# A change to a kernel

A Trainium2 kernel in Tile. Each change is traced through the code before it is run; then its result is given, and at the end why.

## The inputs

From the reference program:

~~~python
kernel_name = 'mk_seq_preln_d2_jaxref_r4_0e266a'
~~~

The reference program's inputs, by name, type and shape:

~~~text
L0_attn_x: float32 [1, 4096, 256]
L0_attn_Wk: float32 [64, 256]
L0_attn_Wv: float32 [64, 256]
L0_attn_Wq: float32 [64, 256]
L0_attn_fast_alpha: float32 []
L0_attn_slow_alpha: float32 []
L0_attn_nm_w1: float32 [128, 64]
L0_attn_nm_b1: float32 [128]
L0_attn_nm_w2: float32 [64, 128]
L0_attn_nm_b2: float32 [64]
L0_attn_ir_w1: float32 [64, 256]
L0_attn_ir_b1: float32 [64]
L0_attn_ir_w2: float32 [1, 64]
L0_attn_ir_b2: float32 [1]
L0_attn_pw: float32 [3, 256]
L0_attn_Wo: float32 [256, 64]
L0_attn_norm_w: float32 [64]
L0_ffn_w_router: float32 [256, 8]
L0_ffn_w1: float32 [8, 256, 1024]
L0_ffn_b1: float32 [8, 1024]
L0_ffn_w2: float32 [8, 1024, 256]
L0_ffn_b2: float32 [8, 256]
L1_attn_time_decay: float32 [256]
L1_attn_time_first: float32 [256]
L1_attn_W_tm: float32 [256, 768]
L1_attn_g1: float32 [256]
L1_attn_b1: float32 [256]
L1_attn_tmk: float32 [1, 1, 256]
L1_attn_tmv: float32 [1, 1, 256]
L1_attn_tmr: float32 [1, 1, 256]
L1_attn_W_cm: float32 [256, 1024]
L1_attn_W_cp: float32 [1024, 256]
L1_attn_g2: float32 [256]
L1_attn_b2: float32 [256]
L1_attn_cmk: float32 [1, 1, 256]
L1_attn_cmr: float32 [1, 1, 256]
L1_ffn_w1_w: float32 [1024, 256]
L1_ffn_w1_s: float32 [1024]
L1_ffn_w2_w: float32 [1024, 256]
L1_ffn_w2_s: float32 [1024]
L1_ffn_h1_w: float32 [1024, 1024]
L1_ffn_h1_s: float32 [1024]
L1_ffn_h2_w: float32 [1024, 1024]
L1_ffn_h2_s: float32 [1024]
L1_ffn_w3_w: float32 [256, 1024]
L1_ffn_w3_s: float32 [256]
~~~

## The kernel

This version passes the check below. Parts that the changes do not touch are left out, as marked.

~~~python
from contextlib import ExitStack
import concourse.bass as bass
import concourse.tile as tile
from concourse import mybir
from concourse.masks import make_identity
from concourse._compat import with_exitstack
F32 = mybir.dt.float32
I32 = mybir.dt.int32
F32R = mybir.dt.float32r
AF = mybir.ActivationFunctionType
ALU = mybir.AluOpType
AX = mybir.AxisListType
P = 128
S = 4096
D = 256
DS = 64
FF = 1024
NE = 8
TB = 512
NB = S // TB
NT = TB // P
PJ = 3 * DS + 3
SL = 256
NSLOT = 2 * S // SL + NE - 1
# ... lines 25 to 39 left out
def mk_seq_kernel(ctx: ExitStack, tc: tile.TileContext, a: dict, out: bass.AP):
    nc = tc.nc
    const = ctx.enter_context(tc.tile_pool(name="const", bufs=1))
    ps = ctx.enter_context(tc.tile_pool(name="ps", bufs=1, space=bass.MemoryType.PSUM))
    def psa(shape, name):
        return ps.tile(shape, F32, tag="a", name=name, bufs=3)
    def psb(shape, name):
        return ps.tile(shape, F32, tag="b", name=name, bufs=3)
    def psc(shape, name):
        return ps.tile(shape, F32, tag="c", name=name, bufs=1)
# ... lines 50 to 54 left out
    dram = ctx.enter_context(tc.tile_pool(name="dram", bufs=1, space=bass.MemoryType.DRAM))
    moe_c = ctx.enter_context(tc.tile_pool(name="moe_c", bufs=1))
    ctx_a = ExitStack()
    ac = ctx_a.enter_context(tc.tile_pool(name="ac", bufs=1))
    X = []
# ... lines 60 to 112 left out
    def bcast(ap, shape):
        return ap.to_broadcast(shape)
    class Plan:
        def __init__(self, steps=()):
            self.steps = list(steps)
        def at(self, time, rank, step):
            self.steps.append((time, rank, len(self.steps), step))
        def run(self):
            for _, _, _, step in sorted(self.steps, key=lambda s: s[:3]):
                step()
    MIX, OUT, FEED, REST = range(4)
# ... lines 124 to 138 left out
    def to_features(src, nt, evac, nm):
        for c in range(2):
            pt = psa([P, nt * P], f"{nm}_pt{c}")
# ... lines 142 to 148 left out
    xe_d = dram.tile([NE * S, D], F32, name="xe_d")
    ys_d = dram.tile([NE * S, D], F32, name="ys_d")
    NF = FF // P
    a1 = ctx_a.enter_context(tc.tile_pool(name="a1", bufs=1))
    a2 = ctx_a.enter_context(tc.tile_pool(name="a2", bufs=2))
# ... lines 154 to 164 left out
    with tc.tile_pool(name="pow", bufs=1) as tmp:
# ... lines 166 to 170 left out
        first = tmp.tile([P, P + 1], F32, name="first")
        nc.gpsimd.memset(first, 0.0)
        nc.gpsimd.memset(first[:, 0:1], 1.0)
        for f in range(2):
            half = slice(f * DS, (f + 1) * DS)
# ... lines 176 to 194 left out
    me = moe_stack.enter_context(tc.tile_pool(name="me", bufs=1, side="right"))
    before = ac.tile([P, NE, NE], F32, name="before")
# ... lines 197 to 218 left out
    run = ac.tile([P, NE], F32, name="run")
# ... lines 220 to 233 left out
    sid = ac.tile([P, NSLOT], F32, name="sid")
    nc.gpsimd.iota(
        sid, pattern=[[1, NSLOT]], base=0, channel_multiplier=0, allow_small_or_imprecise_dtypes=True
    )
    slots = ac.tile([P, NSLOT], F32, name="slots")
# ... lines 239 to 242 left out
    NFULL, FULL = 4, NB - 4
# ... lines 244 to 258 left out
        base=0, channel_multiplier=-1,
    )
    NS2 = SL // P
# ... lines 262 to 268 left out
    plan = Plan()
# ... lines 270 to 286 left out
    def flipped(z, c, nm):
        pt = z["pt"] = psb([P, TB], f"{nm}_pt{c}")
# ... lines 289 to 292 left out
    def project(b):
# ... lines 294 to 304 left out
        def flip(c):
            flipped(y, c, f"xnT_{b}")
        def keep(c):
# ... lines 308 to 339 left out
            y["ph"] = psb([P, TB], f"ph_{b}")
            nc.tensor.matmul(y["ph"], w_nm1, y["vh"], start=True, stop=True)
# ... lines 342 to 448 left out
    def factors(b, i):
# ... lines 450 to 452 left out
        def flip():
# ... lines 454 to 459 left out
        def keep():
# ... lines 461 to 481 left out
            y["pt"] = psb([P, 2, P], f"pt{j}_{t_}")
            for f in range(2):
                nc.tensor.transpose(y["pt"][:, f, :], y["L"][:, f, 0, :], ident)
# ... lines 485 to 574 left out
    def finish(b):
# ... lines 576 to 606 left out
        def neural():
            ns = z["ns"] = a2.tile([DS, TB], F32, tag="ns", name=f"ns_{b}")
            last = memory["ns"]
# ... lines 610 to 631 left out
            on = y["on"] = a1.tile([P, NT, DS], F32, tag="on", name=f"on_{b}")
# ... lines 633 to 640 left out
            nc.vector.tensor_reduce(rm, y["on"], AX.X, ALU.add)
# ... lines 642 to 662 left out
        def add_out(g):
            nc.vector.tensor_tensor(
                X[b][:, 2 * g : 2 * g + 2, :], X[b][:, 2 * g : 2 * g + 2, :], y["px"], ALU.add
            )
        for t, rank, fn in (
            (56, REST, errors), (56.5, REST, offsets), (57, REST, squares), (57.5, REST, scaled),
            (59.5, REST, surprise), (61.5, REST, spread), (60.5, REST, reads), (61.5, REST, reads2),
            (63, MIX, flip_u), (63.5, REST, updates),
            (65, REST, neural), (68, MIX, flip_n), (68.5, REST, add_neural), (70, REST, squares_o),
            (71, REST, roots_o), (73, REST, norm_o), (75, MIX, flip_o), (75.5, REST, keep_o),
            (77, MIX, lambda: out_(0)), (77.5, REST, lambda: add_out(0)),
            (78, MIX, lambda: out_(1)), (78.5, REST, lambda: add_out(1)),
        ):
            plan.at(4 * PACE * b + t, rank, fn)
    def route(b):
        y = {}
        bs = slice(b * NT, (b + 1) * NT)
        sh = [P, NT, NE, NE]
        def mom(i):
            moments(b, y, "ln1", i)
            if i == 3:
                nc.sync.dma_start(
                    out=x1_d[b * TB : (b + 1) * TB, :].rearrange("(i p) d -> p i d", p=P), in_=X[b]
# ... lines 686 to 693 left out
        def flip(c):
            flipped(y, c, f"xr_{b}")
        def keep(c):
            if c == 0:
                y["xT"] = a1.tile([P, 2, TB], F32, tag="xnT", name=f"xrT_{b}")
            nc.scalar.copy(y["xT"][:, c, :], y["pt"])
        def logits():
            y["pl"] = psb([P, NT, NE], f"pl_{b}")
            for i in range(NT):
                for c in range(2):
                    nc.tensor.matmul(
                        y["pl"][:, i, :], y["xT"][:, c, i * P : (i + 1) * P], w_rt[:, c, :],
                        start=(c == 0), stop=(c == 1),
                    )
        def below():
            mx = a2.tile([P, NT], F32, tag="mx", name=f"rmx_{b}")
            nc.vector.tensor_reduce(mx, y["pl"], AX.X, ALU.max)
            y["pr"] = a2.tile([P, NT, NE], F32, tag="rp", name=f"rp_{b}")
            nc.vector.tensor_tensor(
                y["pr"], y["pl"], bcast(mx.unsqueeze(2), [P, NT, NE]), ALU.subtract
# ... lines 714 to 716 left out
        def probs():
            pr = y["pr"]
            sm = a2.tile([P, NT], F32, tag="sm", name=f"rs_{b}")
            nc.vector.tensor_reduce(sm, pr, AX.X, ALU.add)
            nc.vector.reciprocal(sm, sm)
            nc.vector.tensor_tensor(pr, pr, bcast(sm.unsqueeze(2), [P, NT, NE]), ALU.mult)
            y["pj"], y["pi"] = bcast(pr.unsqueeze(2), sh), bcast(pr.unsqueeze(3), sh)
        def equal():
            y["eq"] = a1.tile(sh, F32, tag="eq", name=f"eq_{b}")
            nc.vector.tensor_tensor(y["eq"], y["pj"], y["pi"], ALU.is_equal)
            nc.vector.tensor_tensor(y["eq"], y["eq"], bcast(before.unsqueeze(1), sh), ALU.mult)
        def ranks():
            gt = a1.tile(sh, F32, tag="gt", name=f"gt_{b}")
            nc.vector.tensor_tensor(gt, y["pj"], y["pi"], ALU.is_gt)
            nc.vector.tensor_tensor(gt, gt, y["eq"], ALU.add)
            y["rk"] = a2.tile([P, NT, NE], F32, tag="rk", name=f"rk_{b}")
            nc.vector.tensor_reduce(y["rk"], gt, AX.X, ALU.add)
        def chosen():
            y["mask"] = a2.tile([P, NT, NE], F32, tag="mask", name=f"mask_{b}")
            nc.vector.tensor_scalar(y["mask"], y["rk"], 1.5, None, ALU.is_lt)
            for q in range(2):
                nc.vector.tensor_scalar(sel[:, q, bs, :], y["rk"], float(q), None, ALU.is_equal)
# ... lines 739 to 745 left out
        def places():
            pc = y["pc"]
            pos = a2.tile([P, NT, NE], F32, tag="pos", name=f"pos_{b}")
            for i in range(NT):
                nc.vector.tensor_tensor(pos[:, i, :], pc[:, 0, i, :], run, ALU.add)
                nc.vector.tensor_tensor(run, pc[:, 1, i, :], run, ALU.add)
            sp = a2.tile([P, 2, NT, NE], F32, tag="sp", name=f"sp_{b}")
            nc.vector.tensor_tensor(
                sp, sel[:, :, bs, :], bcast(pos.unsqueeze(1), [P, 2, NT, NE]), ALU.mult
            )
            nc.vector.tensor_reduce(place[:, :, bs], sp, AX.X, ALU.add)
            nc.vector.tensor_copy(placei[:, :, bs], place[:, :, bs])
        def firsts():
            y["sc"] = a2.tile([P, 2, NT], F32, tag="sc", name=f"sc_{b}")
            nc.vector.tensor_scalar(y["sc"], place[:, :, bs], 1.0 / SL, None, ALU.mult)
            si = a2.tile([P, 2, NT], I32, tag="si", name=f"si_{b}")
# ... lines 762 to 773 left out
            after = a2.tile([P, 2 * NT], F32, tag="after", name=f"after_{b}")
# ... lines 775 to 782 left out
        def entries():
            sn = [P, NSLOT, 2 * NT]
            y["en"] = a1.tile(sn, F32, tag="en", name=f"en_{b}")
            nc.vector.tensor_tensor(
                y["en"], bcast(y["nr"].unsqueeze(1), sn), bcast(sid.unsqueeze(2), sn), ALU.is_equal
            )
            nc.vector.tensor_tensor(
                y["en"], y["en"],
                bcast(y["sf"].rearrange("p q i -> p (q i)").unsqueeze(1), sn), ALU.mult,
            )
        def table():
            es = a2.tile([P, NSLOT], F32, tag="es", name=f"es_{b}")
            nc.vector.tensor_reduce(es, y["en"], AX.X, ALU.add)
            nc.vector.tensor_tensor(slots, slots, es, ALU.add)
        def sends(q):
            for i in range(NT):
                t = b * NT + i
                send(
                    nc.gpsimd.indirect_dma_start(
                        out=xe_d,
                        out_offset=bass.IndirectOffsetOnAxis(ap=placei[:, q, t : t + 1], axis=0),
# ... lines 804 to 806 left out
        def gates():
            sg = a2.tile([P, 2, NT, NE], F32, tag="sp", name=f"sg_{b}")
            nc.vector.tensor_tensor(
                sg, sel[:, :, bs, :], bcast(y["pr"].unsqueeze(1), [P, 2, NT, NE]), ALU.mult
            )
            nc.vector.tensor_reduce(gate[:, :, bs], sg, AX.X, ALU.add)
        for t, rank, fn in (
            *((i / 2, REST, lambda i=i: mom(i)) for i in range(NT)), (1.5, REST, roots),
            *((3.5 + i / 2, REST, lambda i=i: norm(i)) for i in range(NT)),
            (6, MIX, lambda: flip(0)), (6.5, REST, lambda: keep(0)),
            (7, MIX, lambda: flip(1)), (7.5, REST, lambda: keep(1)),
            (9, MIX, logits), (9.5, REST, below), (12, REST, exps), (14, REST, probs),
            (15, REST, equal), (16, REST, ranks), (17, REST, chosen), (19, MIX, counts),
            (19.5, REST, places), (20.5, REST, lambda: sends(0)), (21.5, REST, lambda: sends(1)),
            (20.5, REST, firsts), (22, MIX, count_firsts), (22.5, REST, numbers), (23.5, REST, entries),
# ... lines 822 to 824 left out
    def full_slots():
        y = {}
        def pick():
            sh, n = [P, NFULL, NE * NFULL], NE * NFULL
            full = a1.tile([P, NE, NFULL], F32, tag="full", name="full")
            nc.vector.tensor_tensor(full, bcast(run.unsqueeze(2), [P, NE, NFULL]), offs, ALU.subtract)
            nc.vector.tensor_scalar(full, full, float(SL), None, ALU.is_ge)
            full = full.rearrange("p e j -> p (e j)")
            rank = a1.tile([P, n], F32, tag="frank", name="frank")
            nc.vector.tensor_tensor_scan(rank, ones[:, :n], full, 0.0, ALU.mult, ALU.add)
            nc.vector.tensor_tensor(rank, rank, full, ALU.mult)
            at = a1.tile(sh, F32, tag="fat", name="fat")
            nc.vector.tensor_tensor(
                at, bcast(rank.unsqueeze(1), sh), bcast(sid[:, 1 : NFULL + 1].unsqueeze(2), sh),
                ALU.is_equal,
            )
            nc.vector.tensor_tensor(
                at, at, bcast(offs.rearrange("p e j -> p (e j)").unsqueeze(1), sh), ALU.mult
            )
            y["off"] = a1.tile([P, NFULL], F32, tag="foff", name="foff")
            nc.vector.tensor_reduce(y["off"], at, AX.X, ALU.add)
            nc.vector.tensor_copy(offk, y["off"][0:1, :])
            ge = a1.tile([1, NFULL, NE], F32, tag="fge", name="fge")
            nc.vector.tensor_tensor(
                ge, bcast(y["off"][0:1].unsqueeze(2), [1, NFULL, NE]),
                bcast(ebase[0:1].unsqueeze(1), [1, NFULL, NE]), ALU.is_ge,
            )
            es = a1.tile([1, NFULL], F32, tag="fes", name="fes")
            nc.vector.tensor_reduce(es, ge, AX.X, ALU.add)
            nc.vector.tensor_scalar(expk, es, -1.0, None, ALU.add)
        def turn():
            y["pB"] = psb([NSLOT, 1], "pfB")
            nc.tensor.matmul(y["pB"], slots, ones[:, 0:1], start=True, stop=True)
        def marks():
            y["B"] = a1.tile([NSLOT, 1], F32, tag="fB", name="fB")
            nc.vector.tensor_copy(y["B"], y["pB"])
            eq = a1.tile([NSLOT, NFULL], F32, tag="feq", name="feq")
            nc.vector.tensor_scalar(eq, y["off"][:NSLOT, :], y["B"], None, ALU.is_equal)
            y["m"] = a1.tile([NSLOT, 1], F32, tag="fm", name="fm")
            nc.vector.tensor_reduce(y["m"], eq, AX.X, ALU.add)
# ... lines 865 to 867 left out
        def without():
            nr = a1.tile([NSLOT, 1], F32, tag="fnr", name="fnr")
            nc.vector.scalar_tensor_tensor(nr, y["m"], float(2 * NSLOT), y["pc"], ALU.mult, ALU.add)
            nc.vector.tensor_tensor(nr, own_sid[:NSLOT], nr, ALU.subtract)
            nc.vector.tensor_scalar(slots, slots, 0.0, None, ALU.mult)
            nc.vector.tensor_scalar(
                slots[:NSLOT, :], sid[:NSLOT, :], nr, y["B"], ALU.is_equal, ALU.mult
            )
            n = a1.tile([P, 1], F32, tag="fn", name="fn")
            nc.vector.tensor_scalar(n, started["n"], -float(NFULL), None, ALU.add)
            started["n"] = n
        for t, rank, fn in (
            (25.2, REST, pick), (25.3, MIX, turn), (26, REST, marks), (26.5, MIX, before_),
# ... lines 881 to 883 left out
    def gelu(out, x, bias):
        nc.scalar.activation(out, x, AF.Gelu_apprx_tanh, bias=bias)
    def full_slot(k, ups, downs):
        z = {}
        def tokens():
            z["e"] = nc.values_load(expk[0:1, k : k + 1], engines=[on.SP], min_val=0, max_val=NE - 1)
            z["row"] = nc.values_load(
                offk[0:1, k : k + 1], engines=[on.SP], min_val=0, max_val=NE * S - SL
            )
            if k < 2:
                if k == 0:
                    early["xg"] = a1.tile([P, NT, D], F32, tag="xn", name="xg_f")
                z["xg"] = early["xg"][:, NS2 * k : NS2 * (k + 1), :]
            else:
                z["xg"] = a1.tile([P, NS2, D], F32, tag=("vh", "hn")[k - 2], name=f"xg_f{k}")
            nc.sync.dma_start(
                out=z["xg"], in_=xe_d[bass.ds(z["row"], SL), :].rearrange("(i p) d -> p i d", p=P)
            )
        def fetch():
            z["w1"] = a2.tile([P, 2, FF], F32, tag="LY0", name=f"w1_f{k}")
            nc.sync.dma_start(
                out=z["w1"], in_=a["w1"][bass.ds(z["e"], 1)].rearrange("e (c p) h -> p (e c) h", p=P)
            )
            z["b1"] = me.tile([P, NF], F32, tag="b1", name=f"b1_f{k}", bufs=2)
            nc.sync.dma_start(out=z["b1"], in_=a["vecs"][:, bass.ds(z["e"] * NF + OB1, NF)])
            z["b2"] = me.tile([P, D], F32, tag="b2", name=f"b2_f{k}", bufs=2)
            nc.sync.dma_start(
                out=z["b2"], in_=a["b2"][bass.ds(z["e"], 1), :].to_broadcast([P, D])
            )
        def fetch2():
            z["w2"] = a2.tile([P, NF, D], F32, tag="LY0", name=f"w2_f{k}")
            nc.sync.dma_start(
                out=z["w2"],
                in_=a["w2"][bass.ds(z["e"], 1)].rearrange("e (c p) n -> p (e c) n", p=P),
            )
        def flip():
            z["pt"] = psa([P, 2, SL], f"pxg_f{k}")
            for c in range(2):
                for i in range(NS2):
                    nc.tensor.transpose(
                        z["pt"][:, c, i * P : (i + 1) * P], z["xg"][:, i, c * P : (c + 1) * P], ident
                    )
        def keep():
            z["xT"] = me.tile([P, 2, SL], F32, tag="xT", name=f"xgT_f{k}")
            nc.vector.tensor_copy(z["xT"], z["pt"])
        def up(h):
            z["ph", h] = psa([P, SL], f"peh_f{k}_{h}")
            for c in range(2):
                nc.tensor.matmul(
                    z["ph", h], z["w1"][:, c, h * P : (h + 1) * P], z["xT"][:, c, :],
                    start=(c == 0), stop=(c == 1),
                )
        def keep_up(h):
            if h == 0:
                z["hT"] = me.tile([P, NF, SL], F32, tag="hT", name=f"hT_f{k}")
            gelu(z["hT"][:, h, :], z["ph", h], z["b1"][:, h : h + 1])
        def down(i, q):
            if q == 0:
                z["px"] = psa([P, D], f"peo_f{k}_{i}")
            for h in (2 * q, 2 * q + 1):
                nc.tensor.matmul(
                    z["px"], z["hT"][:, h, i * P : (i + 1) * P], z["w2"][:, h, :],
                    start=(h == 0), stop=(h == NF - 1),
                )
        def add(i):
            if i == 0:
                z["y"] = me.tile([P, NS2, D], F32, tag="y", name=f"y_f{k}", bufs=2)
            nc.vector.tensor_tensor(z["y"][:, i, :], z["px"], z["b2"], ALU.add)
        def store():
            nc.sync.dma_start(
                out=ys_d[bass.ds(z["row"], SL), :].rearrange("(i p) d -> p i d", p=P), in_=z["y"]
            )
        plan.at(FULL_AT, REST, tokens)
        if k == 0:
            plan.at(FULL_AT + 0.1, REST, fetch)
            plan.at(FULL_AT + 0.2, REST, fetch2)
        plan.at(ups[0] - 2, MIX, flip)
        plan.at(ups[0] - 1.5, OUT, keep)
        du, dd = (ups[1] - ups[0]) / NF, (downs[1] - downs[0]) / NF
        for h in range(NF):
            plan.at(ups[0] + du * h, FEED, lambda h=h: up(h))
            plan.at(ups[0] + du * (h + 1), OUT, lambda h=h: keep_up(h))
        for i in range(NS2):
            for q in range(NF // 2):
                plan.at(downs[0] + dd * (4 * i + q), FEED, lambda i=i, q=q: down(i, q))
            plan.at(downs[0] + dd * (4 * i + 4), OUT, lambda i=i: add(i))
        plan.at(downs[1] + 0.1, REST, store)
        return fetch, fetch2
# ... lines 972 to 978 stand in the diff
        off = a1.tile([1, NREST], F32, tag="toff", name="off")
        nc.vector.tensor_copy(off, po)
        nc.vector.tensor_copy(t["off"], off)
        sn = [1, NREST, NE]
        ge = a1.tile(sn, F32, tag="tge", name="ge")
        nc.vector.tensor_tensor(
            ge, bcast(off.unsqueeze(2), sn), bcast(ebase[0:1].unsqueeze(1), sn), ALU.is_ge
        )
# ... lines 987 to 997 stand in the diff
    at = (
        ((END - 25, END - 17), (END - 17, END - 5)), ((END - 5, END + 3), (END + 3, END + 12.5)),
        ((END + 13, END + 21), (END + 21, END + 29)), ((END + 29, END + 37), (END + 37, END + 45)),
    )
    plan.at(END + 25.5, REST, table_end)
    loads = [full_slot(k, *at[k]) for k in range(NFULL)]
    for k in range(1, NFULL):
        plan.at(at[k - 1][0][1] + 0.1, REST, loads[k][0])
        plan.at(at[k - 1][1][1] + 0.2, REST, loads[k][1])
    for b in range(NB):
        project(b)
        for i in range(NT):
            factors(b, i)
        finish(b)
        route(b)
    with tc.manual_schedule(engines={on.PE, on.Activation, on.DVE, on.SP}):
        plan.run()
    expi, offi, counti = early["exp"], early["off"], early["n"]
# ... lines 1016 to 1018 left out
    mw = moe_stack.enter_context(tc.tile_pool(name="mw", bufs=2, side="right", reuse_waits="tile"))
    mt = moe_stack.enter_context(tc.tile_pool(name="mt", bufs=2, side="right", reuse_waits="tile"))
# ... lines 1021 to 1025 left out
    flag = moe_c.tile([P, 1], F32, name="flag")
    flagi = moe_c.tile([1, 1], I32, name="flagi")
    FFP = [(nm, src, j, CH // n, n) for nm, src, k, n in FFW for j in range(0, k, CH // n)]
    odd = mt.tile([P, len(FFP)], F32, name="odd", bufs=1)
    def ff_check(plan, time, q):
# ... lines 1031 to 1037 left out
        def differences():
# ... lines 1039 to 1041 left out
            nc.vector.tensor_reduce(
                odd[:, q : q + 1], z["t"].rearrange("p c n -> p (c n)"), AX.X, ALU.max
            )
        for k, step in ((0, load), (11, differences)):
            plan.at(time + k, REST, step)
    def ff_flag():
        nc.vector.tensor_reduce(flag, odd, AX.X, ALU.max)
        pfl = psc([1, P], "pfl")
        nc.tensor.transpose(pfl, flag, ident)
        nc.vector.tensor_reduce(flag[0:1, :], pfl, AX.X, ALU.max)
        nc.vector.tensor_copy(flagi, flag[0:1, :])
    w_tm = rw.tile([P, 2, 3 * D], F32, name="w_tm")
    w_cm = rw.tile([P, 2, FF], F32, name="w_cm")
# ... lines 1055 to 1081 stand in the diff
                    out=z["w1"], in_=a["w1"][bass.ds(e, 1)].rearrange("e (c p) h -> p (e c) h", p=P)
                )
                z["b1"] = mw.tile([P, NF], F32, tag="b1", name=f"b1_{s}", bufs=3)
                nc.sync.dma_start(out=z["b1"], in_=a["vecs"][:, bass.ds(e * NF + OB1, NF)])
                z["e"] = e
                z["b2"] = mw.tile([P, D], F32, tag="b2", name=f"b2_{s}", bufs=3)
                nc.sync.dma_start(out=z["b2"], in_=a["b2"][bass.ds(e, 1), :].to_broadcast([P, D]))
            def fetch2():
                z["w2"] = mw.tile([P, NF, D], F32, tag="w2", name=f"w2_{s}")
                nc.sync.dma_start(
                    out=z["w2"],
                    in_=a["w2"][bass.ds(z["e"], 1)].rearrange("e (c p) n -> p (e c) n", p=P),
                )
# ... lines 1095 to 1119 stand in the diff
                for h in (2 * k, 2 * k + 1):
                    nc.tensor.matmul(
                        z["px"], z["hT"][:, h, i * P : (i + 1) * P], z["w2"][:, h, :],
                        start=(h == 0), stop=(h == NF - 1),
                    )
            def add(i):
                if i == 0:
                    z["y"] = mt.tile([P, NS2, D], F32, tag="y", name=f"y_{s}")
# ... lines 1128 to 1154 stand in the diff
                lambda w=w, nm=nm: nc.sync.dma_start(
                    out=w, in_=a[nm].rearrange("(c p) n -> p c n", p=P)
                ),
            )
        for q in range(len(FFP)):
            ff_check(plan, 12 * q, q)
        plan.at(12 * len(FFP) + 4, REST, ff_flag)
        return plan
    def other_slots(s):
# ... lines 1164 to 1170 stand in the diff
    NI = TC // P
    mhalf = moe_c.tile([P, 2, NI], F32, name="mhalf")
    nc.gpsimd.memset(mhalf, -0.5)
    def root_of(rs, var):
        nc.vector.tensor_scalar(rs, var, LN_EPS, None, ALU.add)
        nc.gpsimd.tensor_tensor(rs, rs, mhalf[:, 0, :], ALU.pow)
    def half_tanh(x):
        nc.scalar.activation(x, x, AF.Tanh, scale=0.5)
    def tokens(d, n):
        return d[n * TC : (n + 1) * TC, :].rearrange("(i p) d -> p i d", p=P)
    TURN = 22
    WHEN = dict(
        load=2, gathers=(-2, -1, 0, 1), combine=12, moments=13, roots=13, norm_a=14, norm_i=14,
# ... lines 1184 to 1189 left out
        up=(57, 58, 60, 61), share_r=60, gate_r=61, down=(66, 67, 68, 69), gated_c=69, total_c=71,
        flip_out=73, result_c=74, done=75,
    )
    def mixing(own, plan):
# ... lines 1194 to 1196 left out
        at = plan.at
# ... lines 1198 to 1223 left out
        def flipped(src, nm):
            pt = psb([P, 2, TC], nm)
            for c in range(2):
                for i in range(NI):
                    nc.tensor.transpose(
                        pt[:, c, i * P : (i + 1) * P], src[:, i, c * P : (c + 1) * P], ident
                    )
            return pt
        def fetch(n):
# ... lines 1233 to 1239 left out
            def gather(q, i):
# ... lines 1241 to 1243 left out
                nc.gpsimd.indirect_dma_start(
                    out=z["yg"][:, q, i, :], out_offset=None, in_=ys_d,
                    in_offset=bass.IndirectOffsetOnAxis(ap=placei[:, q, t : t + 1], axis=0),
# ... lines 1247 to 1252 left out
        def time_mix(n):
# ... lines 1254 to 1288 left out
            def keep_i():
                xiT = z["xiT"] = c2.tile([P, 2, TC], F32, tag="fT", name=f"xiT_{n}")
                for c in range(2):
                    nc.scalar.activation(
                        xiT[:, c, :], z["pi"][:, c, :], AF.Identity, scale=col("g1", c),
                        bias=col("b1", c),
# ... lines 1295 to 1318 left out
            for rank, step in (
                (REST, combine), (REST, moments), (REST, roots), (REST, norm_a), (MIX, flip_a),
                (REST, keep_a), (REST, norm_i), (MIX, flip_i), (REST, keep_i),
            ):
                at(base + WHEN[step.__name__], rank, step)
            for j in range(3):
                at(base + WHEN["project"][j], MIX, lambda j=j: project(j))
                at(base + WHEN["share"][j], REST, lambda j=j: share(j))
                at(base + WHEN["mix"][j], REST, lambda j=j: mix(j))
        def wkv(n):
# ... lines 1329 to 1337 left out
            def keep(nm, y):
                nc.vector.tensor_copy(carry[nm], y[:, :, -1:])
            def maxima():
                m = with_last("wm", "m")
                for h in range(2):
                    nc.vector.tensor_tensor_scan(
                        m[:, h, 1:], bcast(col("wd", h), [P, TC]), z["kvr", 0][:, h, :],
                        carry["m"][:, h, :], ALU.add, ALU.max,
                    )
                keep("m", m)
# ... lines 1348 to 1360 left out
            def sums():
# ... lines 1362 to 1367 left out
                keep("s", s_)
            def logs():
                nc.scalar.activation(z["eb"], z["s"], AF.Ln, bias=eps8)
            def differences():
                bb = with_last("wa", "bb")
                nc.vector.tensor_tensor(bb[:, :, 1:], z["m"][:, :, 1:], z["eb"], ALU.add)
                keep("bb", bb)
# ... lines 1375 to 1402 left out
            def state():
# ... lines 1404 to 1409 left out
                keep("aa", aa)
# ... lines 1411 to 1431 left out
            for rank, step in (
                (REST, maxima), (REST, steps), (REST, decays), (REST, sums), (MIX, logs),
                (REST, differences), (REST, sides), (REST, weights), (REST, gates), (REST, values),
                (REST, state), (REST, total), (REST, divide), (REST, gated), (REST, result),
            ):
                at(base + WHEN[step.__name__], rank, step)
            for q in range(4):
                at(base + WHEN["invert"][q], REST, lambda q=q: invert(q))
        def channel_mix(n, turn):
# ... lines 1441 to 1461 left out
            def flip():
                z["pc"] = flipped(z["xn"], f"xcT_{n}")
            def keep():
# ... lines 1465 to 1479 left out
            def up(g, h):
                pk = z["pk", g, h] = psb([P, 2, TC], f"pcm_{n}_{g}_{h}")
                for u in range(2):
                    j = 4 * g + 2 * u + h
                    for c in range(2):
                        nc.tensor.matmul(
                            pk[:, u, :], w_cm[:, c, j * P : (j + 1) * P], z["xnT"][:, c, :],
                            start=(c == 0), stop=(c == 1),
                        )
            def mix(g, h):
                nc.vector.scalar_tensor_tensor(
                    z["k2"][:, g, h], z["pk", g, h], col("cmk", h),
                    bcast(z["xk"][:, h : h + 1, :], [P, 2, TC]), ALU.mult, ALU.add,
# ... lines 1493 to 1505 left out
            def down(c, half):
                if c == 0 and half == 0:
                    z["pv"] = psc([P, 2, TC], f"pcp_{n}")
                for q in range(NF // 2):
                    g, h, u = half, q // 2, q % 2
                    j = 4 * g + 2 * u + h
                    nc.tensor.matmul(
                        z["pv"][:, c, :], w_cp[:, j, c * P : (c + 1) * P], z["k2"][:, g, h, u, :],
                        start=(half == 0 and q == 0), stop=(half == 1 and q == NF // 2 - 1),
# ... lines 1515 to 1523 left out
                z["py"] = psb([P, NI, D], f"py_{n}")
# ... lines 1525 to 1532 left out
            for rank, name, step in (
                (MIX, "flip_back", flip_back), (REST, "moments_c", moments), (REST, "roots_c", roots),
                (REST, "norm_c", norm), (MIX, "flip_c", flip), (REST, "keep_c", keep),
                (REST, "shares", shares), (REST, "share_r", share_r), (OUT, "gate_r", gate_r),
                (REST, "gated_c", gated), (REST, "total_c", total), (MIX, "flip_out", flip_out),
                (REST, "result_c", result),
            ):
                at(base + WHEN[name], rank, step)
            for (g, h), t in zip(((0, 0), (0, 1), (1, 0), (1, 1)), WHEN["up"]):
                at(base + t, MIX, lambda g=g, h=h: up(g, h))
                for q, step in ((1, mix), (2, relu), (2, square)):
                    at(base + t + q, REST, lambda step=step, g=g, h=h: step(g, h))
            for (c, half), t in zip(((0, 0), (0, 1), (1, 0), (1, 1)), WHEN["down"]):
                at(base + t, MIX, lambda c=c, half=half: down(c, half))
        chunks = []
        for n in range(NC):
            fetch(n)
# ... lines 1550 to 1554 left out
    def ff_norm(cf, at, n, x, time):
# ... lines 1556 to 1572 left out
        for t, step in ((1, moments), (1, roots), (2, norm)):
            at(time + t, REST, step)
        return lambda: z["xn"]
    def ff_split(own, plan):
        d2 = own.enter_context(tc.tile_pool(name="d2", bufs=2, reuse_waits="tile"))
        at = plan.at
        TP = 2 * TC
# ... lines 1580 to 1585 left out
        def halves(tag, shape, nm, bufs=None):
# ... lines 1587 to 1594 left out
        def pair(p, two, base):
            z = {"part": {}}
            def flip(g):
                z["pt"] = psf([P, 2, TC], f"xfT_{two[g][0]}")
                for c in range(2):
                    for i in range(NI):
                        nc.tensor.transpose(
                            z["pt"][:, c, i * P : (i + 1) * P],
                            two[g][1]()[:, i, c * P : (c + 1) * P], ident,
                        )
            def keep(g):
# ... lines 1606 to 1608 left out
                nc.scalar.copy(hi, z["pt"])
                nc.vector.tensor_tensor(lo, z["pt"], hi.bitcast(F32), ALU.subtract)
            def fetch(q):
                w = d2.tile([P, FF], F32R, tag="part", name=f"part_{p}_{q}", bufs=4)
                if q < 4:
                    v = w.rearrange("p (i c n) -> p i c n", i=2, c=2)
                    cut = slice(2 * q * P, 2 * (q + 1) * P)
# ... lines 1616 to 1628 left out
            def first(j):
# ... lines 1630 to 1636 left out
            def layer(l, src, j, half):
                nm = ("sh1", "sh2")[l]
                if half == 0:
                    z[nm, j] = psf([P, TP], f"p{nm}_{p}_{j}")
                for k in range(half * NF // 2, (half + 1) * NF // 2):
                    product(z[nm, j], z["part"][4 + NF * l + j][:, k, :], z[src], k, NF)
            def last(i, ks):
# ... lines 1644 to 1656 left out
            def act(nm, j):
# ... lines 1658 to 1660 left out
                if nm == "h0":
                    sl = d2.tile([P, TP], F32, tag="sl", name=f"sl_{p}_{j}")
                    nc.scalar.activation(sl, z["h0", j, 0], AF.Silu, scale=col("s1", j))
                    nc.vector.scalar_tensor_tensor(
                        h, z["h0", j, 1], col("s2", j), sl, ALU.mult, ALU.mult
# ... lines 1666 to 1677 left out
            def scale(i):
# ... lines 1679 to 1682 left out
                else:
                    nc.vector.tensor_tensor(
                        z["ot", 1], z["two"], bcast(cols("s3").unsqueeze(1), [P, NI, D]), ALU.mult
                    )
            def store(g):
                nc.vector.tensor_tensor(z["ot", g], z["ot", g], z["xo", g], ALU.add)
                nc.sync.dma_start(out=tokens(out, two[g][0]), in_=z["ot", g])
            for g in range(2):
                for rank, step in ((MIX, flip), (REST, keep)):
                    at(max(two[g][2] + 4.5, CUT), rank, lambda step=step, g=g: step(g))
                for t, rank, step in ((44, REST, again), (49, REST, store)):
                    at(base + t + 2 * g, rank, lambda step=step, g=g: step(g))
            for j in range(NF):
                at(base + 6 + j, FEED, lambda j=j: first(j))
                at(base + 7 + j, OUT, lambda j=j: act("h0", j))
                at(base + 7 + j + (1.2 if j < NF - 1 else 0.1), OUT, lambda j=j: split("h0", j))
            for l, src in ((0, "h0"), (1, "sh1")):
                t = base + 14 + 2 * NF * l
                for j in range(NF):
                    for half in range(2):
                        at(
                            t + 2 * j + half, FEED,
                            lambda l=l, src=src, j=j, half=half: layer(l, src, j, half),
                        )
                    at(t + 2 * j + 2, OUT, lambda l=l, j=j: act(("sh1", "sh2")[l], j))
                    at(t + 2 * j + (2.1 if j < NF - 1 else 2), OUT, lambda l=l, j=j: split(("sh1", "sh2")[l], j))
            at(base + 46, FEED, lambda: last(0, range(NF - 2)))
            at(base + 46.5, FEED, lambda: last(1, range(NF - 2)))
            at(base + 47, FEED, lambda: last(0, range(NF - 2, NF)))
            at(base + 47, FEED, lambda: last(1, range(NF - 2, NF)))
            for i in range(2, 2 * NI):
                at(base + 46 + i, FEED, lambda i=i: last(i, range(NF)))
            for i in range(3):
                at(base + (50 if i == 2 else 48), OUT, lambda i=i: scale(i))
            for q in range(4 + 2 * NF + 2):
                at(base + 2 * q + (1.6 if q == 2 else 0.3), MIX, lambda q=q: fetch(q))
        return pair
    def ff_whole(own):
        d1 = own.enter_context(tc.tile_pool(name="d1", bufs=1))
        d2 = own.enter_context(tc.tile_pool(name="d2", bufs=2))
# ... lines 1723 to 1729 left out
        for b in range(NB):
# ... lines 1731 to 1737 left out
            to_features(xn, NT, lambda c, pt: nc.vector.tensor_copy(xnT[:, c, :], pt), f"xgT_{b}")
            cur = d2.tile([P, NF, TB], F32, tag="h", name=f"g0_{b}")
            for j in range(NF):
# ... lines 1741 to 1746 left out
                sl = d2.tile([P, TB], F32, tag="sl", name=f"gl_{b}_{j}")
                nc.scalar.activation(sl, p1, AF.Silu, scale=col("s1", j))
                nc.vector.scalar_tensor_tensor(cur[:, j, :], p2, col("s2", j), sl, ALU.mult, ALU.mult)
# ... lines 1750 to 1769 left out
                nc.gpsimd.tensor_tensor(ot[:, i, :], ot[:, i, :], xb[:, i, :], ALU.add)
            nc.sync.dma_start(
                out=out[b * TB : (b + 1) * TB, :].rearrange("(i p) d -> p i d", p=P), in_=ot
            )
    front = Plan()
    chunks = mixing(ctx_r, front)
    chunks = chunks[1:] + chunks[:1]
    cf = ctx_r.enter_context(tc.tile_pool(name="cf", bufs=1))
    chunks = [(n, x, time, ff_norm(cf, front.at, n, x, time)) for n, x, time in chunks]
    front.steps.sort(key=lambda s: s[:3])
    later = [s for s in front.steps if s[0] >= CUT]
    both = first_slots()
    for t, rank, _, step in front.steps[: len(front.steps) - len(later)]:
# ... lines 1783 to 1790 stand in the diff
        pair = ff_split(own, plan)
        for n, x, time, _ in chunks:
            plan.at(time, REST, lambda n=n, x=x: nc.sync.dma_start(out=tokens(x2_d, n), in_=x()))
        for p in range(NC // 2):
            two = [(n, xn, time) for n, _, time, xn in chunks[2 * p : 2 * p + 2]]
            pair(p, two, two[1][2])
        with tc.manual_schedule():
            plan.run()
    ctx_r.close()
    inexact = nc.values_load(flagi, min_val=0, max_val=1)
    with tc.If(inexact > 0):
        with ExitStack() as own:
            ff_whole(own)
def kernel(**inputs):
# ... lines 1805 to 1814 left out
    def spread(v):
        return _np.broadcast_to(v.reshape(1, -1), (P, v.size))
    A0, M0, A1, M1 = "L0_attn_", "L0_ffn_", "L1_attn_", "L1_ffn_"
    parts = {
# ... lines 1819 to 1824 left out
        "b1e": chunks(g[M0 + "b1"]),
# ... lines 1826 to 1828 left out
        "b1": chunks(g[A1 + "b1"]),
# ... lines 1830 to 1841 left out
    lay = {
        "x": g[A0 + "x"].reshape(S, D),
# ... lines 1844 to 1854 left out
        "w1": g[M0 + "w1"],
# ... lines 1856 to 1874 left out
    out = nc.dram_tensor("out_dram", (S, D), F32, kind="ExternalOutput").ap()
# ... lines 1876 to 1878 left out
    return _np.asarray(r.results[0]["out_dram"]).reshape(1, S, D)
~~~

## The check

Each version is built for the chip and then run in the instruction-level simulator with its race detector on. The run must end, and the outputs must be finite and agree with the reference within bounds. A version can fail by a data race, a semaphore race, a deadlock, NaN or inf, wrong values, a read of memory that it has not written, or a refusal by the build. The simulator fills memory that was never written with NaN and refuses most reads of bytes that still belong to an earlier tile. Tile gives a tile its slot at its first write; tiles of one tag take their slots in the order in which the code first writes them, while other ready work may be reordered; a deadlock over slots is found when the kernel is built.

## Change 1, to the kernel above

~~~diff
--- before.py
+++ after.py
@@ -972,7 +972,7 @@
     def table_end():
         t = dict(
             exp=moe_c.tile([1, NREST], I32, name="expi"), off=moe_c.tile([1, NREST], I32, name="offi"),
-            n=moe_c.tile([1, 1], I32, name="counti"),
+            n=moe_c.tile([1, 1], I32, name="counti"), late=moe_c.tile([1, 1], I32, name="latei"),
         )
         po = psb([1, NREST], "po_t")
         nc.tensor.matmul(po, ones[:, 0:1], slots[:, :NREST], start=True, stop=True)
@@ -987,11 +987,31 @@
         es = a1.tile([1, NREST], F32, tag="tes", name="es")
         nc.vector.tensor_reduce(es, ge, AX.X, ALU.add)
         nc.vector.tensor_scalar(t["exp"], es, -1.0, None, ALU.add)
-        nc.vector.tensor_copy(t["n"], started["n"][0:1, :])
+        n = started["n"][0:1, :]
+        nc.vector.tensor_copy(t["n"], n)
+        sh, few = [1, NHALF, NE], slice(NSURE - NHALF, NSURE)
+        mid = a1.tile([1, NHALF], F32, tag="tmid", name="mid")
+        nc.vector.tensor_scalar(mid, off[:, few], float(P), None, ALU.add)
+        over = a1.tile(sh, F32, tag="tover", name="over")
+        nc.vector.tensor_tensor(
+            over, bcast(run[0:1].unsqueeze(1), sh), bcast(mid.unsqueeze(2), sh), ALU.is_gt
+        )
+        nc.vector.tensor_tensor(over, over, ge[:, few, :], ALU.mult)
+        most = a1.tile([1, NHALF + 1], F32, tag="tmost", name="most")
+        nc.vector.tensor_reduce(most[:, :NHALF], over, AX.X, ALU.max)
+        nc.vector.tensor_tensor(
+            mid, sid[0:1, few], bcast(n, [1, NHALF]), ALU.is_lt
+        )
+        nc.vector.tensor_tensor(most[:, :NHALF], most[:, :NHALF], mid, ALU.mult)
+        nc.vector.tensor_scalar(most[:, NHALF:], n, float(NSURE), None, ALU.is_gt)
+        late = a1.tile([1, 1], F32, tag="tlate", name="late")
+        nc.vector.tensor_reduce(late, most, AX.X, ALU.max)
+        nc.vector.tensor_copy(t["late"], late)
         early.update(t)
     on = mybir.EngineType
     early = {}
     NREST = NSLOT - NFULL
+    NSURE, NHALF = 2 * S // SL + 3 - NFULL, 3
     FULL_AT = 4 * PACE * FULL + ROUTE + 28
     END = 4 * PACE * (NB - 1) + LAST
     full_slots()
@@ -1055,27 +1075,36 @@
     w_cp = rw.tile([P, NF, D], F32, name="w_cp")
     SLOT = 2 * NF
     CUT = 121.5
-    NSURE = 2 * S // SL + 3 - NFULL
     AMONG = ((0, 0.0), (6, 8.3), (7, 9.5), (8, 12.5), (12, 24.5), (22, 3.0 * SLOT))
     def among(t):
         turn, t = t // TURN, t % TURN
         for (t0, at0), (t1, at1) in zip(AMONG, AMONG[1:]):
             if t0 <= t < t1:
                 return 13 * SLOT + 3 * SLOT * turn + at0 + (at1 - at0) * (t - t0) / (t1 - t0)
-    def experts(slots, last):
+    def experts(slots, half, first=0):
         plan = Plan()
-        s0 = slots[0]
+        s0, last = slots[0], slots[-1]
+        def start(s):
+            if s <= half:
+                return SLOT * (s - s0)
+            return SLOT * (half - s0) + NF * (s - half) + NF // 2
+        def size(s):
+            return NF // 2 if s >= half else NF
+        def second(s):
+            return start(s + 1) + size(s + 1) if s < last else start(s) + size(s)
         def slot(s):
             z = {}
+            n = 1 if s >= half else NS2
+            sl = n * P
             def fetch():
                 e = nc.values_load(expi[0:1, s : s + 1], engines=[on.SP], min_val=0, max_val=NE - 1)
                 z["row"] = nc.values_load(
                     offi[0:1, s : s + 1], engines=[on.Pool], min_val=0, max_val=NE * S - SL
-                )
+                ) + first
                 z["xg"] = mt.tile([P, NS2, D], F32, tag="xg", name=f"xg_{s}", bufs=3)
                 nc.gpsimd.dma_start(
-                    out=z["xg"],
-                    in_=xe_d[bass.ds(z["row"], SL), :].rearrange("(i p) d -> p i d", p=P),
+                    out=z["xg"][:, :n, :],
+                    in_=xe_d[bass.ds(z["row"], sl), :].rearrange("(i p) d -> p i d", p=P),
                 )
                 z["w1"] = mw.tile([P, 2, FF], F32, tag="w1", name=f"w1_{s}")
                 nc.sync.dma_start(
@@ -1095,25 +1124,25 @@
             def flip():
                 z["pt"] = psa([P, 2, SL], f"pxg_{s}")
                 for c in range(2):
-                    for i in range(NS2):
+                    for i in range(n):
                         nc.tensor.transpose(
                             z["pt"][:, c, i * P : (i + 1) * P], z["xg"][:, i, c * P : (c + 1) * P],
                             ident,
                         )
             def keep():
                 z["xT"] = mt.tile([P, 2, SL], F32, tag="xT", name=f"xgT_{s}")
-                nc.vector.tensor_copy(z["xT"], z["pt"])
+                nc.vector.tensor_copy(z["xT"][:, :, :sl], z["pt"][:, :, :sl])
             def up(h):
                 z["ph", h] = psa([P, SL], f"peh_{s}_{h}")
                 for c in range(2):
                     nc.tensor.matmul(
-                        z["ph", h], z["w1"][:, c, h * P : (h + 1) * P], z["xT"][:, c, :],
+                        z["ph", h][:, :sl], z["w1"][:, c, h * P : (h + 1) * P], z["xT"][:, c, :sl],
                         start=(c == 0), stop=(c == 1),
                     )
             def keep_up(h):
                 if h == 0:
                     z["hT"] = mt.tile([P, NF, SL], F32, tag="hT", name=f"hT_{s}")
-                gelu(z["hT"][:, h, :], z["ph", h], z["b1"][:, h : h + 1])
+                gelu(z["hT"][:, h, :sl], z["ph", h][:, :sl], z["b1"][:, h : h + 1])
             def down(i, k):
                 if k == 0:
                     z["px"] = psa([P, D], f"peo_{s}_{i}")
@@ -1128,27 +1157,30 @@
                 nc.vector.tensor_tensor(z["y"][:, i, :], z["px"], z["b2"], ALU.add)
             def store():
                 nc.gpsimd.dma_start(
-                    out=ys_d[bass.ds(z["row"], SL), :].rearrange("(i p) d -> p i d", p=P), in_=z["y"]
-                )
-            base = SLOT * (s - s0)
-            plan.at(base - SLOT - NF + 0.5 if s > s0 + 1 else s - s0 - 20, REST, fetch)
-            plan.at(base - 0.1 if s > s0 + 1 else s - s0 - 20, REST, fetch2)
-            plan.at(base - NF + 0.5, MIX, flip)
-            plan.at(base - NF + 1, OUT, keep)
+                    out=ys_d[bass.ds(z["row"], sl), :].rearrange("(i p) d -> p i d", p=P),
+                    in_=z["y"][:, :n, :],
+                )
+            base = start(s)
+            free = s > s0 + 1
+            plan.at(start(s - 2) + size(s - 2) + 0.5 if free else s - s0 - 20, REST, fetch)
+            plan.at(second(s - 2) + size(s - 2) - 0.1 if free else s - s0 - 20, REST, fetch2)
+            plan.at(base - (start(s) - start(s - 1)) // 2 + 0.5, MIX, flip)
+            plan.at(base - (start(s) - start(s - 1)) // 2 + 1, OUT, keep)
+            step = size(s) / NF
             for h in range(NF):
-                plan.at(base + h, FEED, lambda h=h: up(h))
-                plan.at(base + h + 1, OUT, lambda h=h: keep_up(h))
-            base += SLOT + (NF if s < last else 0)
-            for i in range(NS2):
+                plan.at(base + h * step, FEED, lambda h=h: up(h))
+                plan.at(base + (h + 1) * step, OUT, lambda h=h: keep_up(h))
+            base = second(s)
+            for i in range(n):
                 for k in range(NF // 2):
                     plan.at(base + 4 * i + k, FEED, lambda i=i, k=k: down(i, k))
                 plan.at(base + 4 * i + 4, OUT, lambda i=i: add(i))
-            plan.at(base + NF, REST, store)
+            plan.at(base + 4 * n, REST, store)
         for s in slots:
             slot(s)
         return plan
     def first_slots():
-        plan = experts(range(NSURE), NSURE - 1)
+        plan = experts(range(NSURE), NSURE - NHALF)
         for k, (w, nm) in enumerate(((w_tm, "W_tm"), (w_cm, "W_cm"), (w_cp, "W_cp"))):
             plan.at(
                 40 + 20 * k, REST,
@@ -1164,7 +1196,7 @@
         if s < NREST:
             with tc.If(n_slots > s):
                 with tc.manual_schedule():
-                    experts([s], s).run()
+                    experts([s], NREST).run()
                 other_slots(s + 1)
     TC = 256
     NC = S // TC
@@ -1783,8 +1815,13 @@
         both.at(among(t), rank, step)
     with tc.manual_schedule():
         both.run()
-    n_slots = nc.values_load(counti, min_val=0, max_val=NREST)
-    other_slots(NSURE)
+    late = nc.values_load(early["late"], min_val=0, max_val=1)
+    with tc.If(late > 0):
+        few = range(NSURE - NHALF, NSURE)
+        with tc.manual_schedule():
+            experts(few, few[0], P).run()
+        n_slots = nc.values_load(counti, min_val=0, max_val=NREST)
+        other_slots(NSURE)
     moe_stack.close()
     with ExitStack() as own:
         plan = Plan(later)
~~~

### Trace

1. Hunks in order.
 - `table_end`: a fourth int tile `latei` in `moe_c`; new a1 tags `tmid`, `tover`, `tmost`, `tlate`; DVE operations that reduce to a 0/1 flag. `NSURE` moves up and `NHALF = 3` is new.
 - `experts(slots, half, first=0)`: new `start`, `size`, `second`; `n` and `sl` per slot; row offset `+ first`.
 - `fetch`, `flip`, `keep`, `up`, `keep_up`, `store`: narrowed to `n` chunks or `sl` columns (tags xg, xT, hT, y, PSUM tag a).
 - Times: fetch, fetch2, flip, keep, up, down and store are re-derived.
 - Callers: `first_slots` passes half = NSURE - NHALF; `other_slots` passes NREST; a new `tc.If(late > 0)` wraps the second halves, the `counti` load and `other_slots`.

2. Constants. NSLOT = 32 + 7 = 39, NREST = 35, NSURE = 32 + 3 - 4 = 31, `few` = 28..30. `table_end` runs from the plan, after `NSURE` and `NHALF` have been assigned, so the closures resolve.

3. Flag shapes. `off[:, few]` is [1,3] and so is `mid`. `run[0:1].unsqueeze(1)` goes to [1,3,8] and `mid.unsqueeze(2)` to [1,3,8], which match `over`. `ge[:, few, :]` is [1,3,8]. The max over X gives `most[:, :3]`, and `most[:, 3:]` comes from `n` [1,1]. `late` reduces all four written columns. `mid` is rewritten by `sid[0:1, few] < n` only after its reader `over`. All operands but the int output tile `latei` are fp32, all are in SBUF on partition 0, legal for DVE, and every byte is written before it is read.

4. Is the flag correct? `ge` is 1 for every expert whose base is at or below `off`, not just the owner. For an earlier expert e, `run[e]` cannot exceed the next base, which is at most `off`, so `run > off + 128` is false. For the owner it is true exactly when rows past the first 128 hold tokens; `pick` uses the same absolute meaning in `run - offs >= SL`. Slots not started are masked by `sid < n`. `n > 31` covers the slots of `other_slots(31)`. No needed row escapes the flag.

5. Times in `first_slots` (NF = 8, SLOT = 16, half = 28, last = 30). start(27) = 432, start(28) = 448, start(29) = 448+8+4 = 460, start(30) = 468. Sizes are 8 below 28 and 4 from there. For early slots: fetch(2) = 0+8+0.5 = 8.5, the old 32-24+0.5; fetch2(2) = 24+8-0.1 = 31.9, the old value; flip(1) = 16-8+0.5, unchanged. In the tail, second(26) = 440, second(27) = 452, second(28) = 464, second(29) = 472, second(30) = 472.

6. Slots 29 and 30 both start `down` at 472. Do their accumulation groups collide? Each has its own `z["px"]`, `peo_29_0` and `peo_30_0`, from tag a with three buffers, and live PSUM tiles never share a bank. `keep_up(30, 7)` is at 472 with rank OUT, before the FEED steps. So hT_30 is complete and the third buffer can be released. Interleaving costs nothing in correctness.

7. Two-buffer tags in the tail. w1_30 at 452.5 follows up(28, 7) at 451.5. w2_29 at 459.9 follows the last down(27) at 459; w2_30 at 467.9 follows the last down(28) at 467. hT_28 at 448.5 follows down(26) at 447; hT_29 at 460.5 follows 459; hT_30 at 468.5 follows 467. xT_30 at 465 follows up(28, 7). y_29 at 476 follows store(27) at 460, and y_30 at 476 follows store(28) at 468. No reuse cycle here.

8. b2 has three buffers: b2_30 on SP at 452.5 needs b2_27, last read by add(27, 1) at 460. Can SP block something that add(27, 1) needs? w2_27 was issued at 431.9, w1_28 at 424.5, w1_29 and b1_29 at 440.5, w2_28 at 447.9; xg_29 is on Pool. up(29) and down(27) therefore need nothing issued on SP inside [452.5, 460] from the experts. The mixing load at local time 2 maps to 448 + 2.8 = 450.8, ahead of the block. Ordinary slots already have the same 7.5-unit gap, and they form no cycle either: fetch(29) at 440.5 against add(26, 1) at 448.

9. Unwritten bytes for n = 1: the DMA fills `xg[:, :1]`; flip writes `pt[:, c, 0:128]`; `keep` copies exactly `[:, :, :128]`; matmul and gelu use `:sl`; down reads hT columns 0..127; add writes `y[:, 0]`; store sends `y[:, :1, :]` to 128 rows. Each read range equals its written range.

10. Could a mixing chunk gather second-half rows of slots 28..30 before the late block? The gathers kept in `both` lie below CUT = 121.5; the last are at 108..111, mapping to about 443..449, already before even the first halves of 28..30 are stored. Tokens needing those slots must thus be in `later`, which runs after the If. The slot ordering itself is in lines left out, but the new code advances no gather.

11. Late block: `experts(range(28, 31), 28, 128)`. start is 0, 12, 20; fetches at -20, -19, 4.5; fetch2 at -20, -19, 19.9; down of 28 at 16..19, before 19.9. The row limit is 32768 - 256 + 128, and 128 more rows end exactly at 32768, in bounds. `z["row"] + first` is the same kind of register expression as `z["e"] * NF + OB1`. An unstarted slot with off 0 recomputes expert 0 rows 128..255 with the same values.

12. `experts([s], NREST)`: s is at most 34, below half = 35, so n = 2. start = 0, second = 8; `keep_up(7)` at 8 has rank OUT before FEED, and down i=1 starts at 12 after add(0). `n_slots` is loaded inside the If before `other_slots` tests it; `counti` and `latei` live in `moe_c`, still open. Nested Ifs already exist in the recursion.

13. Space: four a1 tiles of at most 96 B of payload per partition and one 4-byte moe_c tile. Growth is a few hundred bytes; the total cannot be formed from the printed lines.

14. Weighing. No certain fault was found. The riskiest new access is b2_30 waiting on add(27, 1), closed by w2_28 at 447.9 and w1_29 at 440.5 having left SP beforehand. Next is skipping the second halves, closed by the `over` and `n > NSURE` terms of the flag. Remaining risks are phase-A space and hidden ordering on `ys_d`. The forecast is a pass.

Verdict before the run: it passes the check (chance of passing: 82 in 100).

### Result

The version passed the check. It also gave the right result on a Trainium2 chip.

## Why change 1 passed

A near version deadlocked:

~~~text
DeadlockException: Deadlock detected!
Tile b2_30_9810 (needed by I-9811, InstDMACopy from kernel.py::1111) is waiting for a slot of tag 'b2' of pool 'mw' (bufs=3); all of that tag's slots are held by b2_27_9450, b2_28_9603, b2_29_9707.
Tile hT_29_9976 (needed by I-9977, InstActivation from kernel.py::885) is waiting for a slot of tag 'hT' of pool 'mt' (bufs=2); all of that tag's slots are held by hT_27_9709, hT_28_9871.
Tile peh_29_2_9986 (needed by I-9987, InstMatmult from kernel.py::1132) is waiting for a slot of tag 'a' of pool 'ps' (bufs=3); all of that tag's slots are held by peh_29_0_9957, peh_29_1_9978, peo_27_0_9954.
[cut]
~~~

From that version to this one:

~~~diff
--- before.py
+++ after.py
@@ -1086,5 +1086,11 @@
         s0, last = slots[0], slots[-1]
         def start(s):
-            return SLOT * (min(s, half) - s0) + NF * max(s - half, 0)
+            if s <= half:
+                return SLOT * (s - s0)
+            return SLOT * (half - s0) + NF * (s - half) + NF // 2
+        def size(s):
+            return NF // 2 if s >= half else NF
+        def second(s):
+            return start(s + 1) + size(s + 1) if s < last else start(s) + size(s)
         def slot(s):
             z = {}
@@ -1156,13 +1162,14 @@
                 )
             base = start(s)
-            plan.at(base - SLOT - NF + 0.5 if s > s0 + 1 else s - s0 - 20, REST, fetch)
-            plan.at(base - 0.1 if s > s0 + 1 else s - s0 - 20, REST, fetch2)
-            plan.at(base - NF + 0.5, MIX, flip)
-            plan.at(base - NF + 1, OUT, keep)
-            step = n / NS2
+            free = s > s0 + 1
+            plan.at(start(s - 2) + size(s - 2) + 0.5 if free else s - s0 - 20, REST, fetch)
+            plan.at(second(s - 2) + size(s - 2) - 0.1 if free else s - s0 - 20, REST, fetch2)
+            plan.at(base - (start(s) - start(s - 1)) // 2 + 0.5, MIX, flip)
+            plan.at(base - (start(s) - start(s - 1)) // 2 + 1, OUT, keep)
+            step = size(s) / NF
             for h in range(NF):
                 plan.at(base + h * step, FEED, lambda h=h: up(h))
                 plan.at(base + (h + 1) * step, OUT, lambda h=h: keep_up(h))
-            base = start(s + 1) + (step * NF if s + 1 >= half else NF) if s < last else base + NF * step
+            base = second(s)
             for i in range(n):
                 for k in range(NF // 2):
~~~

The easiest place to break is the tail, where slots 28 to 30 take only 4 time units of `up`. PE, Activation and SP follow the plan order, and the tag buffers are few.

In the near version `start` gave 448, 456 and 464. Its `step` for slot 27 was 1, so `down(27)` ran at 456 to 463, beside `up(29)` at 456 to 459.5. The message shows the cycle: `hT_29` waits while `hT_27` and `hT_28` hold both buffers. `peh_29_2` waits behind `peh_29_0`, `peh_29_1` and `peo_27_0`. Those `peh` tiles need `keep_up(29, ...)`, which needs `hT_27` freed by the last of `down(27)`, and that stands on PE behind `up(29, 2)` at 457.

The `b2_30` line is likely a second cycle. That fetch stood at 440.5 on SP ahead of `w2_28` at 447.9; `down(28)` at 460 needs `w2_28` and stands ahead of the rest of `down(27, 1)`, which must end before `add(27, 1)` reads and so frees `b2_27`.

In the passing version `NF * (s - half) + NF // 2` puts `start(29)` at 460, and `second(27)` is 448 + 4 = 452, so `down(27)` ends at 459 first. `start(s - 2) + size(s - 2) + 0.5` moves fetch 30 to 452.5, behind `w2_28`. The slot rule is the message's; the times come from the code.

The trace in hindsight. The forecast was right. Steps 5, 7 and 8 decided it: the tail times, `hT_29` at 460.5 after the last `down(27)` at 459, and `w2_28` leaving SP at 447.9 before `b2_30` at 452.5. Step 14 names only the `b2_30` wait as the riskiest; the `hT` and tag `a` cycle was equally close, and step 7 closes its `hT` part.

Step 10 rested on left-out gather ordering, step 13 on a space total that cannot be formed, step 8 partly on the left-out base of the mixing load, and step 11 on left-out `ebase` values. The pass settles that the build finds room and no slot cycle. Whether the test inputs enter the `late > 0` block is not shown, so its values stay open.

To carry over. When a hand-ordered pipeline shortens some stages, recompute the times at the boundary between long and short slots. Check that the last reader of each buffer precedes, on its in-order queue, any step that waits for the tile reusing it.
